# A change to a kernel

A Trainium2 kernel in raw Bass. Each change is traced through the code before it is run; then its result is given, and at the end why.

## The inputs

The reference program's inputs, by name, type and shape:

~~~text
L0_attn_x: float32 [2, 2048, 256]
L0_attn_means: float32 [8, 256]
L0_attn_prompt_weight: float32 [16, 256]
L0_attn_x_proj_weight: float32 [64, 256]
L0_attn_dt_projs_weight: float32 [256, 32]
L0_attn_dt_projs_bias: float32 [256]
L0_attn_A_logs: float32 [256, 16]
L0_attn_Ds: float32 [256]
L0_ffn_w_gate: float32 [256, 8]
L0_ffn_w1: float32 [8, 256, 512]
L0_ffn_w3: float32 [8, 256, 512]
L0_ffn_w2: float32 [8, 512, 256]
~~~

## The kernel

This version passes the check below. Parts that the changes do not touch are left out, as marked.

~~~python
from contextlib import ExitStack
import concourse.bass as bass
from concourse import mybir
F32 = mybir.dt.float32
U32 = mybir.dt.uint32
I32 = mybir.dt.int32
ALU = mybir.AluOpType
ACT = mybir.ActivationFunctionType
AX = mybir.AxisListType.X
P = 128
BATCH, LEN, D = 2, 2048, 256
TOK = BATCH * LEN
NT = TOK // P
KC = D // P
NB = 8
NS, DTR = 16, 32
NX = DTR + 2 * NS
E, H = 8, 512
HC = H // P
ROWW = D + 2
FT = (2 * TOK) // P + E - 1
FTP = FT + 1
CH = 512
NCH = TOK // CH
CPB = LEN // CH
TPC = CH // P
DG = 32
# ... lines 28 to 38 stand in the diff
            return ctx.enter_context(nc.sbuf_tensor(name, shape, dt))
        def sem(name):
# ... lines 41 to 43 left out
        xs_d = dram("xs_d", [TOK, ROWW])
        xe_d = dram("xe_d", [FTP * P, ROWW])
        bc_d = dram("bc_d", [NCH, 2 * NS, CH])
        dd_d = dram("dd_d", [NCH * D, 2 * CH])
        acc_d = dram("acc_d", [TOK, D])
        y_d = dram("y_d", [2 * TOK + 2 * P, D])
        ring = sb("ring", [P, RING, NH, CH])
        bc = sb("bc", [P, 2, 2, NH, CH])
        late = sb("late", [P, 2 * 2 * CH + 2 * TPC * D])
        dd = late[:, 0:2048].rearrange("p (s r c) -> p s r c", s=2, r=2)
        w1 = sb("w1", [P, E * KC * H])
        w3 = sb("w3", [P, E * KC * H])
        w2x = sb("w2x", [P, NT * ROWW])
        w2 = w2x[:, 0:E * HC * D]
        row = w2x[:, :].rearrange("p (t c) -> p t c", c=ROWW)
        row_u = row.bitcast(U32)
        ya = late[:, 2048:3072].rearrange("p (t c) -> p t c", t=TPC)
        yb = late[:, 3072:4096].rearrange("p (t c) -> p t c", t=TPC)
        idb = sb("idb", [P, TPC], U32)
        ids = sb("ids", [P, NT], U32)
        state = sb("state", [P, G * NH])
        keep = sb("keep", [P, NCH])
        aneg = sb("aneg", [P, G * NH])
        ident = sb("ident", [P, P])
        fold = sb("fold", [P, DG])
        y1 = sb("y1", [P, P])
        meta = sb("meta", [P, SPI, 2])
        etab = sb("etab", [1, FTP], I32)
        pool = sb("pool", [P, 5128])
        xr = pool[:, 0:512].rearrange("p (s c) -> p s c", s=2)
        xt = pool[:, 512:1024].rearrange("p (s c) -> p s c", s=2)
# ... lines 75 to 87 stand in the diff
        dtb = sb("dtb", [1, D])
        one_row = sb("one_row", [1, CH])
        cpT = sb("cpT", [NB, NX])
        lo_c = sb("lo_c", [NB, NCH])
        hi_c = sb("hi_c", [NB, NCH])
        prob2 = sb("prob2", [P, NT])
# ... lines 94 to 154 left out
        pnat = cut(D, NS)
        xpnat = cut(D, NX)
# ... lines 157 to 175 stand in the diff
        out_ready out_put ye_put0 ye_put1 yb_put parts_in0 parts_in1 parts_in2 parts_in3 parts_in4 parts_in5 parts_in6
        parts_in7""".split()
        S = {n: sem(n) for n in names}
# ... lines 179 to 182 left out
        def apart(eng):
            eng.sem_inc(S["passed"], 1)
        def unit_index(chunk, g):
            return chunk * G + g
        @block.sync
        def _(sp):
# ... lines 189 to 191 left out
            with sp.Fori(1, NCH // 2) as i:
                for h in range(2):
                    sp.wait_ge(x_sem[h], 16 * i)
                    apart(sp)
                    sp.dma_start(xin[:, bass.ds(8 * i + 4 * h, TPC), :],
                                 x_v[bass.ds(2 * i + h, 1), :, :, :].rearrange("o p j d -> (o p) j d")).then_inc(x_sem[h], 16)
            sp.wait_ge(S["pad_ready"], 3)
            for s in range(2):
                sp.dma_start(xe_d.rearrange("(t s p) c -> s p t c", p=P, s=2)[s],
                             pad[:, s:s + 1, :].to_broadcast([P, FTP // 2, ROWW])).then_inc(S["pad_put"], 16)
            with sp.Fori(0, E) as e:
# ... lines 203 to 226 stand in the diff
                    apart(sp)
                    sp.wait_ge(S["dbu_done"], 2 * (unit_index(c, g) - 1))
                apart(sp)
                for q in range(P // DG):
                    sp.dma_start(dd[DG * q:DG * q + DG, g % 2, :, :].rearrange("p k c -> p (k c)"),
                                 dd_d[bass.ds(unit_index(c, g) * DG, DG), :]).then_inc(dd_in[g % 2], 16)
            def load_bc(c, parity):
                for q in range(P // DG):
                    for r in range(2):
                        n = r * NS + NH * q
                        src = bc_d[bass.ds(c, 1), n:n + NH, :].rearrange("o n c -> o (n c)").to_broadcast([DG, NH * CH])
                        sp.dma_start(bc[DG * q:DG * q + DG, parity, r, :, :] if isinstance(parity, int) else
                                     bc[DG * q:DG * q + DG, bass.ds(parity, 1), r, :, :], src).then_inc(S["bc_in"], 16)
            def load_w2():
                sp.wait_ge(S["xe_put1"], 16 * NT)
                sp.wait_ge(S["xe_put2"], 16 * NT)
# ... lines 243 to 273 stand in the diff
                sp.dma_start(xr[:, parity, :], v[:, 0:D]).then_inc(xr_in[parity], 16)
                sp.dma_start(meta[:, slot, :], v[:, D:ROWW]).then_inc(xr_in[parity], 16)
# ... lines 276 to 304 stand in the diff
                             w1[:, TPC * D * q:TPC * D * q + TPC * D]).then_inc(S["out_put"], 16)
            sp.wait_ge(S["bc_in"], 128 * (NCH + 1))
            sp.wait_ge(S["out_put"], 16 * NCH)
        @block.gpsimd
        def _(po):
# ... lines 310 to 351 left out
            def put_expert(j, slot, parity):
                po.wait_ge(S["ye_done"], j + 2)
                apart(po)
                po.indirect_dma_start(y_d[:, :], bass.IndirectOffsetOnAxis(ap=meta.bitcast(U32)[:, slot, 0:1], axis=0),
                                      ye[:, parity, :], None).then_inc(S[f"ye_put{parity}"], 16)
            def add_scan(c, n):
                po.wait_ge(S["yb_done"], c + 1)
                apart(po)
                po.indirect_dma_start(acc_d[:, :], bass.IndirectOffsetOnAxis(ap=idb[:, n:n + 1], axis=0), yb[:, n, :], None,
# ... lines 361 to 382 stand in the diff
        @block.scalar
        def _(ac):
            n_const = 0
            for dst, src in ((mnat, means_in), (pnat, prompt_in), (xpnat, xproj_in),
# ... lines 387 to 408 left out
            with ac.Fori(0, NCH // 2) as i:
                for h in range(2):
# ... lines 411 to 415 left out
                    for k, src in enumerate((fa[h], fb[h])):
                        ac.copy(xnT[:, h, k, :], src[:, :]).then_inc(S["ln_ev"], 1)
            ac.wait_ge(S["sqrt_v"], 1)
            ac.activation(rn, var, ACT.Sqrt, scale=float(D)).then_inc(S["sqrt_done"], 1)
            ac.wait_ge(S["gap_ready"], 1)
            ac.activation(pr, pr, ACT.Exp).then_inc(S["exp_gap"], 1)
# ... lines 422 to 451 stand in the diff
                if not (isinstance(c, int) and c == 0 and g < RING):
                    ac.wait_ge(S["sum_done"], u - RING + 1)
                for n in range(NH):
                    ins = ac.activation(ring[:, g % RING, n, :], dd[:, g % 2, 0, :], ACT.Exp,
                                        scale=aneg[:, NH * g + n:NH * g + n + 1])
                ins.then_inc(S["exp_done"], 1)
            def take_y(c, g, last=False):
                u = unit_index(c, g)
                ac.wait_ge(S["ytr_done"], u + 1)
                if not last:
# ... lines 462 to 472 stand in the diff
                u = unit_index(c, g)
# ... lines 474 to 494 stand in the diff
            def tanh(j, parity):
                ac.wait_ge(S["a_done"], j + 1)
                ac.activation(sg[:, parity, :], fa[parity][:, :], ACT.Tanh, scale=0.5).then_inc(S["tanh_done"], 1)
            def evac_ht(j):
                ac.wait_ge(S["htr_done"], j + 1)
                ac.copy(ht, pt[:, :]).then_inc(S["ht_done"], 1)
            def evac_y(j, parity, slot, before):
                ac.wait_ge(S["w2_done"], j + 1)
                ac.wait_ge(S[f"ye_put{parity}"], before)
                ac.activation(ye[:, parity, :], py[:, 0:D], ACT.Copy, scale=meta[:, slot, 1:2]).then_inc(S["ye_done"], 1)
            ac.sem_inc(S["ye_done"], 1)
# ... lines 506 to 543 stand in the diff
            def link(ins, base=0):
                chained[0] += 1
                ins.then_inc(S["chain"], 1)
                ve.wait_ge(S["chain"], base + chained[0])
            ve.memset(pad[:, :, 0:D], 0.0).then_inc(S["pad_ready"], 1)
            ve.sem_inc(S["acc_ready"], 1)
# ... lines 550 to 673 left out
            with ve.Fori(0, NCH) as q:
                x_q = xin[:, bass.ds(TPC * q, TPC), :]
                ve.wait_ge(S["acc_ready"], q + 1)
                link(ve.tensor_tensor(skip, row[:, bass.ds(TPC * q, TPC), 0:D],
                                      dsb.rearrange("p (o d) -> p o d", o=1).to_broadcast([P, TPC, D]), ALU.mult), q)
# ... lines 679 to 703 stand in the diff
                for half2 in range(2):
                    b_rows = bc[:, parity, 0, 2 * half2:2 * half2 + 2, :] if isinstance(parity, int) else \
                        bc[:, bass.ds(parity, 1), 0, 2 * half2:2 * half2 + 2, :].rearrange("p o n c -> p (o n) c")
                    if not (isinstance(c, int) and c == 0 and g == 0 and half2 == 0):
# ... lines 708 to 714 left out
                    for m in range(2):
                        n = 2 * half2 + m
                        r = ring[:, g % RING, n, :]
                        ve.tensor_tensor_scan(r, r, pb[:, CH * m:CH * m + CH], state[:, NH * g + n:NH * g + n + 1],
                                              ALU.mult, ALU.add).then_inc(S["scan_done"], 1)
# ... lines 720 to 758 stand in the diff
                ve.tensor_tensor(a, a, b2, ALU.add).then_inc(S["out_ready"], 1)
        @block.tensor
        def _(pe):
# ... lines 762 to 764 left out
            for k in range(KC):
# ... lines 766 to 770 left out
                ins = pe.transpose(pt[0:DTR, 192 + P * k:192 + P * k + P], dtnat[:, k, :], ident[:, :])
# ... lines 772 to 777 left out
            def turn_tokens(q):
# ... lines 779 to 781 left out
                for t in range(TPC):
                    pe.wait_ge(S["ln_rows"], TPC * q + t + 1)
                    for k, dst in enumerate((fa[h], fb[h])):
                        ins = pe.transpose(dst[:, P * t:P * t + P], row[:, TPC * q + t, P * k:P * k + P], ident[:, :])
                ins.then_inc(S["ln_tr"], 1)
            turn_tokens(0)
            for q in range(NCH):
# ... lines 789 to 791 left out
                for t in range(TPC):
                    col = 16 * (TPC * q + t)
                    for k in range(KC):
                        ins = pe.matmul(py[:, col:col + 16], xnT[:, q % 2, k, P * t:P * t + P], wg[:, k, :],
                                        start=(k == 0), stop=(k == KC - 1))
                ins.then_inc(S["ln_mm"], 1)
            pe.wait_ge(S["masks_ready"], 1)
            pe.wait_ge(S["pool_const"], 2)
            masks = mk.rearrange("p a t k -> p (a t k)")
# ... lines 801 to 826 stand in the diff
                pe.wait_ge(S["hc_done"], u + 1)
                if not (isinstance(c, int) and c == 0 and g == 0):
# ... lines 829 to 835 stand in the diff
                u = unit_index(c, g)
# ... lines 837 to 854 stand in the diff
                    ins = pe.transpose(pt[:, P * k:P * k + P], xr[:, parity, P * k:P * k + P], ident[:, :])
                ins.then_inc(S["xtr_done"], 1)
            def expert_of(j):
                apart(pe)
# ... lines 859 to 865 stand in the diff
                    ins.then_inc(done, 1)
            def turn_h(j, parity):
                pe.wait_ge(S["silu_done"], j + 1)
                for k in range(HC):
                    ins = pe.transpose(pt[:, P * k:P * k + P], sg[:, parity, P * k:P * k + P], ident[:, :])
                ins.then_inc(S["htr_done"], 1)
            def down(j, e):
                pe.wait_ge(S["ht_done"], j + 1)
                for k in range(HC):
                    ins = pe.matmul(py[:, 0:D], ht[:, P * k:P * k + P],
                                    w2[:, bass.ds(e * (HC * D) + D * k, D)], start=(k == 0), stop=(k == HC - 1))
                ins.then_inc(S["w2_done"], 1)
            pe.wait_ge(S["pr_de"], KC * NCH)
            pe.wait_ge(S["pr_xd"], NCH)
            pe.wait_ge(S["w13_in"], 16 * 2 * E)
            turn_x(0, 0, 32)
# ... lines 882 to 923 stand in the diff
def kernel(**inputs):
    import numpy as _np
# ... lines 926 to 941 left out
~~~

## The check

Each version is built for the chip and then run in the instruction-level simulator with its race detector on. The run must end, and the outputs must be finite and agree with the reference within bounds. A version can fail by a data race, a semaphore race, a deadlock, NaN or inf, wrong values, a read of memory that it has not written, or a refusal by the build. The simulator fills memory that was never written with NaN and refuses most reads of bytes that still belong to an earlier tile.

## Change 1, to the kernel above

~~~diff
--- before.py
+++ after.py
@@ -28,11 +28,10 @@
 G = D // DG
 NH = 4
 RING = 4
-SPI = 10
-TURNS = NCH - 1
+SPI = G
+REST = range(SPI * NCH + 1, FT)
 EPS_LN, EPS_NORM = 1e-5, 1e-12
 BIG = 3.0e38
-UNIT_OF_STEP = {0: 0, 1: 1, 2: 2, 3: 3, 5: 4, 6: 5, 7: 6, 8: 7}
 def program(nc, x_in, means_in, prompt_in, xproj_in, dtw_in, dtb_in, alog_in, ds_in, gate_in, w1_in, w3_in, w2_in, out):
     with ExitStack() as ctx:
         def sb(name, shape, dt=F32):
@@ -75,13 +74,16 @@
         sg = pool[:, 1024:2048].rearrange("p (s c) -> p s c", s=2)
         ht = pool[:, 2048:2560]
         ye = pool[:, 2560:3072].rearrange("p (s c) -> p s c", s=2)
-        xsr = pool[:, 0:TPC * ROWW].rearrange("p (t c) -> p t c", c=ROWW)
-        ut = pool[:, 1032:2056].rearrange("p (k c) -> p k c", k=KC)
-        xd = pool[:, 2056:2568]
-        el = [pool[:, 2568:3080], late[:, 3072:3584]]
-        ddst = [pool[:, 3080:4104].rearrange("p (k c) -> p k c", k=2), pool[:, 4104:5128].rearrange("p (k c) -> p k c", k=2)]
+        flat = ring[:, :, :, :].rearrange("p a b c -> p (a b c)")
+        def prep_buffers(v, el1, osort):
+            return dict(xsr=v[:, 0:TPC * ROWW].rearrange("p (t c) -> p t c", c=ROWW),
+                        ut=v[:, 1032:2056].rearrange("p (k c) -> p k c", k=KC), xd=v[:, 2056:2568], el=[v[:, 2568:3080], el1],
+                        dd=[v[:, 3080 + 1024 * h:4104 + 1024 * h].rearrange("p (k c) -> p k c", k=2) for h in range(KC)],
+                        osort=osort)
+        osort0 = sb("osort0", [NB, CH])
+        prep = [prep_buffers(pool, late[:, 3072:3584], osort0[:, :]),
+                prep_buffers(flat, flat[:, 5128:5640], flat[0:NB, 5640:6152])]
         over = late[0:NB, 3584:4096]
-        osort = sb("osort", [NB, CH])[:, :]
         iota512 = sb("iota512", [NB, CH])
         xprojT = sb("xprojT", [P, KC, NX])
         dtwT = sb("dtwT", [DTR, D])
@@ -157,19 +159,23 @@
         dtnat = cut(KC * DTR).rearrange("p (k r) -> p k r", k=KC)
         mT = cut(KC * NB).rearrange("p (k r) -> p k r", k=KC)
         pT = cut(KC * NS).rearrange("p (k r) -> p k r", k=KC)
-        skip = pool[:, 0:TPC * D].rearrange("p (t c) -> p t c", c=D)
+        skip = pool[:, 5128 - TPC * D:5128].rearrange("p (t c) -> p t c", c=D)
         def ps(name, cols):
             return ctx.enter_context(nc.psum_tensor(name, [P, cols], F32))
         pb = ps("pb", 1024)
         fa = [ps("fa0", 512), ps("fa1", 512)]
         fb = [ps("fb0", 512), ps("fb1", 512)]
+        pz = fb[1]
         pt = ps("pt", 512)
         py = ps("py", 512)
+        rows_ps = [(fa[0][:, :], fb[0][:, :]), (pb[:, 0:512], pb[:, 512:1024])]
+        x_ps = [fa[1], py]
+        delta_ps = [fb[1], pt]
         names = """passed x_in0 x_in1 const_in pad_ready pad_put w13_in w2_in ln_stats ln_sd ln_rows ln_tr ln_ev
         ln_mm acc_ready acc_put pool_const dve_const small_tr small_cp cp_ready norm_sq norm_sqrt
         norm_ready sqrt_v sqrt_done chain masks_ready ranks_ready gap_ready exp_gap probs_ready pos_ready
         ffn_pos_ready pool_step xs_put0 xs_put1 xe_put1 xe_put2 aneg_exp
-        xs_in pr_tr pr_ut pr_os pr_x pr_xd pr_dp pr_ab pr_ex pr_ln pr_de pr_du bc_put dd_put0 dd_put1 pr_ids
+        xs_in0 xs_in1 pr_tr pr_ut pr_os pr_x pr_xd pr_dp pr_ab pr_ex pr_ln pr_de pr_du bc_put0 bc_put1 dd_put00 dd_put01 dd_put10 dd_put11 pr_ids pr_re
         bc_in dd_in0 dd_in1 exp_done dbu_done scan_done keep_done h_ready hc_done sum_done y1_done ytr_done
         ya_done yb_done idb_done
         xr_in0 xr_in1 xtr_done xt_done a_done b_done tanh_done s1_done silu_done htr_done ht_done w2_done ye_done
@@ -203,24 +209,23 @@
                 for w, src in ((w1, w1_in), (w3, w3_in)):
                     sp.dma_start(w[:, bass.ds(e * (KC * H), KC * H)].rearrange("p (k h) -> p k h", k=KC),
                                  src[bass.ds(e, 1), :, :].rearrange("o (k p) h -> (o p) k h", p=P)).then_inc(S["w13_in"], 16)
+            xs_v = xs_d.rearrange("(q j p) c -> q p j c", p=P, j=TPC)
+            def load_sorted(c):
+                sp.wait_ge(S[f"xs_put{c // CPB}"], 16 * NT // BATCH)
+                if c >= 2:
+                    sp.wait_ge(S["pr_tr"], c - 1)
+                    sp.wait_ge(S["pr_ids"], c - 1)
+                sp.dma_start(prep[c % 2]["xsr"], xs_v[c]).then_inc(S[f"xs_in{c % 2}"], 16)
+            load_sorted(0)
             acc_v = acc_d.rearrange("(q j p) d -> q p j d", p=P, j=TPC)
             for q in range(NCH):
                 sp.wait_ge(S["acc_ready"], q + 2)
                 sp.dma_start(acc_v[q], xin[:, TPC * q:TPC * q + TPC, :]).then_inc(S["acc_put"], 16)
-            xs_v = xs_d.rearrange("(q j p) c -> q p j c", p=P, j=TPC)
-            def load_sorted(c):
-                sp.wait_ge(S[f"xs_put{c // CPB}"], 16 * NT // BATCH)
-                if c == 0:
-                    sp.wait_ge(S["acc_ready"], NCH + 1)
-                else:
-                    sp.wait_ge(S["pr_tr"], c)
-                    sp.wait_ge(S["pr_ids"], c)
-                sp.dma_start(xsr, xs_v[c]).then_inc(S["xs_in"], 16)
             def store_dd(c):
                 for h in range(KC):
                     sp.wait_ge(S["pr_du"], KC * c + h + 1)
                     sp.dma_start(dd_d[D * c + P * h:D * c + P * h + P, :],
-                                 ddst[h].rearrange("p k c -> p (k c)")).then_inc(S[f"dd_put{h}"], 16)
+                                 prep[c % 2]["dd"][h].rearrange("p k c -> p (k c)")).then_inc(S[f"dd_put{c % 2}{h}"], 16)
             def load_dd(c, g):
                 if not (isinstance(c, int) and c == 0 and g < 2):
                     sp.wait_ge(S["exp_done"], unit_index(c, g) - 1)
@@ -243,31 +248,25 @@
                 for e in range(E):
                     sp.dma_start(w2[:, e * HC * D:(e + 1) * HC * D].rearrange("p (k d) -> p k d", k=HC),
                                  w2_in[e].rearrange("(k p) d -> p k d", p=P)).then_inc(S["w2_in"], 16)
-            load_sorted(0)
-            store_dd(0)
-            sp.wait_ge(S["dd_put0"], 16)
-            sp.wait_ge(S["dd_put1"], 16)
-            load_dd(0, 0)
-            sp.wait_ge(S["bc_put"], 16)
-            load_bc(0, 0)
-            load_dd(0, 1)
+            sp.wait_ge(S["acc_put"], 16 * NCH)
             load_sorted(1)
-            for k in range(G):
-                if 0 < k < G - 1:
-                    load_dd(0, k + 1)
-                if k + 2 < NCH:
-                    load_sorted(k + 2)
-                if k + 1 < NCH:
-                    store_dd(k + 1)
-                if k == 3:
-                    load_w2()
-                if k == 2:
-                    sp.wait_ge(S["bc_put"], 32)
-                    sp.wait_ge(S["bc_in"], 128)
-                    load_bc(1, 1)
-            sp.wait_ge(S["dd_put0"], 16 * NCH)
-            sp.wait_ge(S["dd_put1"], 16 * NCH)
-            sp.wait_ge(S["bc_put"], 16 * NCH)
+            for c in range(NCH):
+                if c + 2 < NCH:
+                    load_sorted(c + 2)
+                store_dd(c)
+                if c == 0:
+                    sp.wait_ge(S["bc_put0"], 16)
+                    load_bc(0, 0)
+                if c == 1:
+                    sp.wait_ge(S["dd_put00"], 16)
+                    sp.wait_ge(S["dd_put01"], 16)
+                    load_dd(0, 0)
+                    load_dd(0, 1)
+            load_w2()
+            for n in range(KC * 2):
+                sp.wait_ge(S[f"dd_put{n // 2}{n % 2}"], 16 * NCH // 2)
+            for n in range(2):
+                sp.wait_ge(S[f"bc_put{n}"], 16 * NCH // 2)
             xe_v = xe_d.rearrange("(t p) c -> t p c", p=P)
             def load_tile(j, parity, slot):
                 v = xe_v[bass.ds(j, 1), :, :].rearrange("o p c -> (o p) c")
@@ -276,29 +275,44 @@
             sp.wait_ge(S["pr_du"], KC * NCH)
             load_tile(0, 0, 0)
             load_tile(1, 1, 1)
-            with sp.Fori(0, TURNS) as i:
+            def turn(c):
                 for s in range(SPI):
-                    j = SPI * i + 1 + s
-                    k = UNIT_OF_STEP.get(s)
-                    if k is not None:
-                        load_dd(i + 1, k)
-                        if k == 3:
-                            sp.wait_ge(S["hc_done"], G * (i + 1))
+                    if not (isinstance(c, int) and s < 2):
+                        load_dd(c, s)
+                    if s == 3:
+                        if not isinstance(c, int):
+                            sp.wait_ge(S["hc_done"], G * c)
                             apart(sp)
-                            sp.wait_ge(S["bc_in"], 128 * (i + 2))
+                        sp.wait_ge(S["bc_in"], 128 * (c + 1))
+                        if not isinstance(c, int):
                             apart(sp)
-                            load_bc((i + 2) % NCH, i % 2)
+                        load_bc((c + 1) % NCH, (c + 1) % 2)
+                    j = SPI * c + 1 + s
                     sp.wait_ge(S["xtr_done"], j)
-                    apart(sp)
+                    if not isinstance(c, int):
+                        apart(sp)
                     load_tile(j + 1, s % 2, (s + 2) % SPI)
-            sp.wait_ge(S["w2_done"], FT)
+            turn(0)
+            with sp.Fori(1, NCH) as c:
+                turn(c)
+            for j in REST:
+                if j + 1 < FT:
+                    sp.wait_ge(S["xtr_done"], j)
+                    load_tile(j + 1, (j + 1) % 2, (j + 1) % SPI)
+            def load_part(dst, src):
+                for q in range(NCH):
+                    part = slice(TPC * D * q, TPC * D * q + TPC * D)
+                    sp.dma_start(dst[:, part], src.rearrange("(p r) d -> p (r d)", p=P)[:, part]).then_inc(S[f"parts_in{q}"], 16)
+            sp.wait_ge(S["sum_done"], G * NCH)
             sp.wait_ge(S["yb_put"], 16 * (TPC * NCH + 1))
+            load_part(flat, acc_d)
+            sp.wait_ge(S["b_done"], FT)
             sp.wait_ge(S["ye_put0"], 16 * ((FT + 1) // 2 + 1))
             sp.wait_ge(S["ye_put1"], 16 * (FT // 2 + 1))
             for q in range(NCH):
-                for dst, src in ((w1, acc_d), (w3, y_d[0:TOK, :]), (w2, y_d[TOK:2 * TOK, :])):
-                    sp.dma_start(dst[:, TPC * D * q:TPC * D * q + TPC * D],
-                                 src.rearrange("(p r) d -> p (r d)", p=P)[:, TPC * D * q:TPC * D * q + TPC * D]).then_inc(S[f"parts_in{q}"], 16)
+                part = slice(TPC * D * q, TPC * D * q + TPC * D)
+                for dst, src in ((w1, y_d[0:TOK, :]), (w3, y_d[TOK:2 * TOK, :])):
+                    sp.dma_start(dst[:, part], src.rearrange("(p r) d -> p (r d)", p=P)[:, part]).then_inc(S[f"parts_in{q}"], 16)
             for q in range(NCH):
                 sp.wait_ge(S["out_ready"], 2 * q + 2)
                 sp.dma_start(out.rearrange("b (p r) d -> (b p) (r d)", p=P // BATCH)[:, TPC * D * q:TPC * D * q + TPC * D],
@@ -361,22 +375,29 @@
                                       compute_op=ALU.add).then_inc(S["yb_put"], 16)
             po.wait_ge(S["acc_put"], 16 * NCH)
             po.wait_ge(S["yb_put"], 16)
-            with po.Fori(0, TURNS) as i:
+            def turn(c):
                 for s in range(SPI):
-                    k = UNIT_OF_STEP.get(s)
-                    if k is not None:
-                        u = unit_index(i + 1, k)
-                        po.wait_ge(S["h_ready"], u + 1)
+                    po.wait_ge(S["h_ready"], unit_index(c, s) + 1)
+                    if isinstance(c, int):
+                        c_rows = bc[:, 0, 1, :, :].rearrange("p n c -> p (n c)")
+                    else:
                         apart(po)
-                        c_rows = bc[:, bass.ds((i + 1) % 2, 1), 1, :, :].rearrange("p o n c -> p (o n c)")
-                        r = ring[:, k % RING, :, :].rearrange("p n c -> p (n c)")
-                        po.tensor_tensor(r, r, c_rows, ALU.mult).then_inc(S["hc_done"], 1)
-                        if k in (3, 4, 5, 6):
-                            add_scan(i, k - 3)
-                    put_expert(SPI * i + s, s, s % 2)
+                        c_rows = bc[:, bass.ds(c % 2, 1), 1, :, :].rearrange("p o n c -> p (o n c)")
+                    r = ring[:, s % RING, :, :].rearrange("p n c -> p (n c)")
+                    po.tensor_tensor(r, r, c_rows, ALU.mult).then_inc(S["hc_done"], 1)
+                    if s in (3, 4, 5, 6) and not isinstance(c, int):
+                        add_scan(c - 1, s - 3)
+                    put_expert(SPI * c + s, s, s % 2)
+            turn(0)
+            with po.Fori(1, NCH) as c:
+                turn(c)
+            for j in REST:
+                put_expert(j - 1, (j - 1) % SPI, (j - 1) % 2)
+                if 3 <= j - REST[0]:
+                    add_scan(NCH - 1, j - REST[0] - 3)
+            for n in range(len(REST) - 3, TPC):
+                add_scan(NCH - 1, n)
             put_expert(FT - 1, (FT - 1) % SPI, (FT - 1) % 2)
-            for n in range(TPC):
-                add_scan(NCH - 1, n)
             po.wait_ge(S["yb_put"], 16 * (TPC * NCH + 1))
             po.wait_ge(S["ye_put0"], 16 * ((FT + 1) // 2 + 1))
             po.wait_ge(S["ye_put1"], 16 * (FT // 2 + 1))
@@ -422,30 +443,35 @@
             ac.activation(aneg[:, :], aneg[:, :], ACT.Exp).then_inc(S["aneg_exp"], 1)
             def take_u(c):
                 ac.wait_ge(S["pr_tr"], c + 1)
-                if c:
-                    ac.wait_ge(S["pr_x"], c)
-                    ac.wait_ge(S["pr_du"], KC * c)
+                if c >= 2:
+                    ac.wait_ge(S["pr_x"], c - 1)
+                    ac.wait_ge(S["pr_du"], KC * (c - 1))
                 for k in range(KC):
-                    ac.copy(ut[:, k, :], (fa[0], fb[0])[k][:, :]).then_inc(S["pr_ut"], 1)
-            def prepare(c):
+                    ac.copy(prep[c % 2]["ut"][:, k, :], rows_ps[c % 2][k]).then_inc(S["pr_ut"], 1)
+            def take_x(c):
+                xd = prep[c % 2]["xd"]
                 ac.wait_ge(S["pr_x"], c + 1)
-                if c:
-                    ac.wait_ge(S["bc_put"], 16 * c)
-                    ac.wait_ge(S["pr_dp"], KC * c)
-                ac.copy(xd[0:NX, :], fa[1][0:NX, :]).then_inc(S["pr_xd"], 1)
+                if c >= 2:
+                    ac.wait_ge(S[f"bc_put{c % 2}"], 16 * (c // 2))
+                    ac.wait_ge(S["pr_dp"], KC * (c - 1))
+                ac.copy(xd[0:NX, :], x_ps[c % 2][0:NX, :]).then_inc(S["pr_xd"], 1)
                 ac.wait_ge(S["pr_xd"], c + 1)
-                ac.dma_start(bc_d[c], xd[DTR:NX, :]).then_inc(S["bc_put"], 16)
+                ac.dma_start(bc_d[c], xd[DTR:NX, :]).then_inc(S[f"bc_put{c % 2}"], 16)
+            def softplus_abs(c):
                 for h in range(KC):
                     ac.wait_ge(S["pr_dp"], KC * c + h + 1)
-                    if c:
-                        ac.wait_ge(S["pr_de"], KC * (c - 1) + h + 1)
-                    ac.activation(el[h], (fb[1], pt)[h][:, :], ACT.Abs).then_inc(S["pr_ab"], 1)
+                    if c >= 2:
+                        ac.wait_ge(S["pr_de"], KC * (c - 2) + h + 1)
+                    ac.activation(prep[c % 2]["el"][h], delta_ps[h][:, :], ACT.Abs).then_inc(S["pr_ab"], 1)
+            def softplus_ln(c):
                 for h in range(KC):
+                    e = prep[c % 2]["el"][h]
                     ac.wait_ge(S["pr_ab"], KC * c + h + 1)
-                    ac.activation(el[h], el[h], ACT.Exp, scale=-1.0).then_inc(S["pr_ex"], 1)
+                    ac.activation(e, e, ACT.Exp, scale=-1.0).then_inc(S["pr_ex"], 1)
                 for h in range(KC):
+                    e = prep[c % 2]["el"][h]
                     ac.wait_ge(S["pr_ex"], KC * c + h + 1)
-                    ac.activation(el[h], el[h], ACT.Ln, bias=1.0).then_inc(S["pr_ln"], 1)
+                    ac.activation(e, e, ACT.Ln, bias=1.0).then_inc(S["pr_ln"], 1)
             def exps(c, g):
                 u = unit_index(c, g)
                 ac.wait_ge(dd_in[g % 2], 64 * (c * (G // 2) + g // 2 + 1))
@@ -462,11 +488,11 @@
                     ac.wait_ge(S["sum_done"], u + 2)
                 if g == 0 and not (isinstance(c, int) and c == 0):
                     ac.wait_ge(S["yb_done"], c)
-                ac.copy(ya[:, :, DG * g:DG * g + DG], py[:, 384:512].rearrange("p (j d) -> p j d", j=TPC)).then_inc(S["ya_done"], 1)
+                ac.copy(ya[:, :, DG * g:DG * g + DG], pz[:, 384:512].rearrange("p (j d) -> p j d", j=TPC)).then_inc(S["ya_done"], 1)
             def hand_over(c):
                 ac.wait_ge(S["ya_done"], G * (c + 1))
                 ac.wait_ge(S["yb_put"], 64 * c + 16)
-                ac.copy(idb[:, :], ids[:, bass.ds(c * TPC, TPC)]).then_inc(S["idb_done"], 1)
+                ac.copy(idb[:, :], ids[:, c * TPC:c * TPC + TPC] if isinstance(c, int) else ids[:, bass.ds(c * TPC, TPC)]).then_inc(S["idb_done"], 1)
                 ac.wait_ge(S["idb_done"], c + 1)
                 ac.copy(yb[:, :, :].rearrange("p t c -> p (t c)"), ya[:, :, :].rearrange("p t c -> p (t c)")).then_inc(S["yb_done"], 1)
             def take_sum(c, g):
@@ -474,21 +500,17 @@
                 ac.wait_ge(S["sum_done"], u + 1)
                 if not (isinstance(c, int) and c == 0 and g == 0):
                     ac.wait_ge(S["ytr_done"], u)
-                ac.copy(y1[:, :], py[:, 256:384]).then_inc(S["y1_done"], 1)
+                ac.copy(y1[:, :], pz[:, 256:384]).then_inc(S["y1_done"], 1)
             take_u(0)
-            prepare(0)
+            take_x(0)
+            for c in range(NCH):
+                if c + 1 < NCH:
+                    take_u(c + 1)
+                softplus_abs(c)
+                if c + 1 < NCH:
+                    take_x(c + 1)
+                softplus_ln(c)
             ac.wait_ge(S["aneg_exp"], 2)
-            ac.wait_ge(S["acc_put"], 16 * NCH)
-            for k in range(G):
-                if k + 1 < NCH:
-                    take_u(k + 1)
-                exps(0, k)
-                if k >= 3:
-                    take_y(0, k - 3)
-                if k >= 2:
-                    take_sum(0, k - 2)
-                if k + 1 < NCH:
-                    prepare(k + 1)
             def evac_xt(j, parity):
                 ac.wait_ge(S["xtr_done"], j + 1)
                 ac.copy(xt[:, parity, :], pt[:, 0:D]).then_inc(S["xt_done"], 1)
@@ -506,38 +528,46 @@
             evac_xt(0, 0)
             tanh(0, 0)
             evac_xt(1, 1)
-            with ac.Fori(0, TURNS) as i:
-                c = i + 1
+            for h in range(KC):
+                ac.wait_ge(S[f"dd_put1{h}"], 16 * NCH // 2)
+            def take_units(c, k):
+                if k >= 3:
+                    take_y(c, k - 3)
+                elif not (isinstance(c, int) and c == 0):
+                    take_y(c - 1, k + G - 3, last=(isinstance(c, int) and k == 2))
+                if k >= 2:
+                    if not (isinstance(c, int) and c == NCH):
+                        take_sum(c, k - 2)
+                elif not (isinstance(c, int) and c == 0):
+                    take_sum(c - 1, k + G - 2)
+            def turn(c):
                 for s in range(SPI):
-                    j = SPI * i + 1 + s
-                    k = UNIT_OF_STEP.get(s)
+                    j = SPI * c + 1 + s
                     tanh(j, (s + 1) % 2)
                     evac_ht(j - 1)
-                    if k is not None:
-                        if k >= 3:
-                            take_y(c, k - 3)
-                        else:
-                            take_y(i, k + G - 3)
-                        if k >= 2:
-                            take_sum(c, k - 2)
-                        else:
-                            take_sum(i, k + G - 2)
+                    take_units(c, s)
                     ac.wait_ge(S["b_done"], j)
                     evac_xt(j + 1, s % 2)
-                    if k is not None:
-                        exps(c, k)
-                    if k == 2:
-                        hand_over(i)
-                    evac_y(j - 1, s % 2, s, 16 * (SPI // 2 * i + s // 2 + 1))
+                    exps(c, s)
+                    if s == 2 and not isinstance(c, int):
+                        hand_over(c - 1)
+                    evac_y(j - 1, s % 2, s, 16 * (SPI // 2 * c + s // 2 + 1))
+            turn(0)
+            with ac.Fori(1, NCH) as c:
+                turn(c)
+            for j in REST:
+                tanh(j, j % 2)
+                evac_ht(j - 1)
+                if j - REST[0] < 3:
+                    take_units(NCH, j - REST[0])
+                if j + 1 < FT:
+                    ac.wait_ge(S["b_done"], j)
+                    evac_xt(j + 1, (j + 1) % 2)
+                if j - REST[0] == 2:
+                    hand_over(NCH - 1)
+                evac_y(j - 1, (j - 1) % 2, (j - 1) % SPI, 16 * ((j - 1) // 2 + 1))
             evac_ht(FT - 1)
             evac_y(FT - 1, (FT - 1) % 2, (FT - 1) % SPI, 16 * ((FT - 1) // 2 + 1))
-            c = NCH - 1
-            take_y(c, G - 3)
-            take_sum(c, G - 2)
-            take_y(c, G - 2)
-            take_sum(c, G - 1)
-            take_y(c, G - 1, last=True)
-            hand_over(c)
         @block.vector
         def _(ve):
             chained = [0]
@@ -679,25 +709,33 @@
                 ve.tensor_tensor(x_q, x_q, skip, ALU.add).then_inc(S["acc_ready"], 1)
             assert chained[0] - before_acc == 1
             chained[0] = before_acc + NCH
+            ve.wait_ge(S["acc_ready"], NCH + 1)
             ve.wait_ge(S["aneg_exp"], 1)
             ve.tensor_scalar(aneg[:, :], aneg[:, :], -1.0, None, ALU.mult).then_inc(S["aneg_exp"], 1)
             def cluster_rows(c):
-                if c:
-                    ve.wait_ge(S["pr_x"], c)
+                if c >= 2:
+                    ve.wait_ge(S["pr_x"], c - 1)
+                osort = prep[c % 2]["osort"]
                 link(ve.tensor_scalar(over, iota512[:, :], hi_c[:, c:c + 1], None, ALU.is_ge))
                 ve.scalar_tensor_tensor(osort, iota512[:, :], lo_c[:, c:c + 1], over, ALU.is_ge, ALU.subtract).then_inc(S["pr_os"], 1)
             def prepare(c):
-                ve.wait_ge(S["xs_in"], 16 * (c + 1))
-                ve.tensor_copy(ids[:, TPC * c:TPC * c + TPC], xsr.bitcast(U32)[:, :, D]).then_inc(S["pr_ids"], 1)
+                ve.wait_ge(S[f"xs_in{c % 2}"], 16 * (c // 2 + 1))
+                buf = prep[c % 2]
+                ve.tensor_copy(ids[:, TPC * c:TPC * c + TPC], buf["xsr"].bitcast(U32)[:, :, D]).then_inc(S["pr_ids"], 1)
+                for h in range(KC):
+                    ve.wait_ge(S["pr_ab"], KC * c + h + 1)
+                    if c >= 2:
+                        ve.wait_ge(S[f"dd_put{c % 2}{h}"], 16 * (c // 2))
+                    ve.tensor_scalar(buf["dd"][h][:, 0, :], delta_ps[h][:, :], 0.0, None, ALU.max).then_inc(S["pr_re"], 1)
                 for h in range(KC):
                     n = KC * c + h
+                    delta, du = buf["dd"][h][:, 0, :], buf["dd"][h][:, 1, :]
                     ve.wait_ge(S["pr_ln"], n + 1)
-                    if c:
-                        ve.wait_ge(S[f"dd_put{h}"], 16 * c)
-                    ve.scalar_tensor_tensor(ddst[h][:, 0, :], (fb[1], pt)[h][:, :], 0.0, el[h], ALU.max, ALU.add).then_inc(S["pr_de"], 1)
+                    ve.wait_ge(S["pr_re"], n + 1)
+                    ve.tensor_tensor(delta, delta, buf["el"][h], ALU.add).then_inc(S["pr_de"], 1)
                     ve.wait_ge(S["pr_de"], n + 1)
                     ve.wait_ge(S["pr_ut"], KC * (c + 1))
-                    ve.tensor_tensor(ddst[h][:, 1, :], ddst[h][:, 0, :], ut[:, h, :], ALU.mult).then_inc(S["pr_du"], 1)
+                    ve.tensor_tensor(du, delta, buf["ut"][:, h, :], ALU.mult).then_inc(S["pr_du"], 1)
             def unit(c, g, parity):
                 u = unit_index(c, g)
                 ve.wait_ge(dd_in[g % 2], 64 * (c * (G // 2) + g // 2 + 1))
@@ -720,39 +758,34 @@
                 ve.wait_ge(S["scan_done"], 4 * u + 4)
                 ve.tensor_copy(state[:, NH * g:NH * g + NH], ring[:, g % RING, :, CH - 1]).then_inc(S["h_ready"], 1)
             cluster_rows(0)
-            prepare(0)
-            ve.wait_ge(S["bc_in"], 128)
-            ve.wait_ge(S["aneg_exp"], 2)
-            for k in range(G):
-                if k + 1 < NCH:
-                    cluster_rows(k + 1)
-                unit(0, k, 0)
-                r = ring[:, k % RING, :, :].rearrange("p n c -> p (n c)")
-                ve.wait_ge(S["h_ready"], k + 1)
-                ve.tensor_tensor(r, r, bc[:, 0, 1, :, :].rearrange("p n c -> p (n c)"), ALU.mult).then_inc(S["hc_done"], 1)
-                if k + 1 < NCH:
-                    prepare(k + 1)
+            for c in range(NCH):
+                if c + 1 < NCH:
+                    cluster_rows(c + 1)
+                prepare(c)
             def silu(j, parity):
                 ve.wait_ge(S["tanh_done"], j + 1)
                 s = sg[:, parity, :]
                 ve.scalar_tensor_tensor(s, s, 1.0, fa[parity][:, :], ALU.add, ALU.mult).then_inc(S["s1_done"], 1)
                 ve.wait_ge(S["s1_done"], j + 1)
                 ve.wait_ge(S["b_done"], j + 1)
-                ve.scalar_tensor_tensor(s, s, 0.5, fb[parity][:, :], ALU.mult, ALU.mult).then_inc(S["silu_done"], 1)
+                ve.scalar_tensor_tensor(s, s, 0.5, fb[0][:, :], ALU.mult, ALU.mult).then_inc(S["silu_done"], 1)
             silu(0, 0)
-            with ve.Fori(0, TURNS) as i:
-                c = i + 1
-                ve.wait_ge(S["h_ready"], G * c)
-                ve.tensor_scalar(state[:, :], state[:, :], keep[:, bass.ds(c, 1)], None, ALU.mult).then_inc(S["keep_done"], 1)
-                ve.wait_ge(S["keep_done"], c)
+            def turn(c):
+                if not isinstance(c, int):
+                    ve.wait_ge(S["h_ready"], G * c)
+                    ve.tensor_scalar(state[:, :], state[:, :], keep[:, bass.ds(c, 1)], None, ALU.mult).then_inc(S["keep_done"], 1)
+                    ve.wait_ge(S["keep_done"], c)
                 ve.wait_ge(S["bc_in"], 128 * (c + 1))
                 for s in range(SPI):
-                    silu(SPI * i + 1 + s, (s + 1) % 2)
-                    k = UNIT_OF_STEP.get(s)
-                    if k is not None:
-                        unit(c, k, (i + 1) % 2)
+                    silu(SPI * c + 1 + s, (s + 1) % 2)
+                    unit(c, s, c % 2)
+            turn(0)
+            with ve.Fori(1, NCH) as c:
+                turn(c)
+            for j in REST:
+                silu(j, j % 2)
             for q in range(NCH):
-                a, b1, b2 = [w[:, TPC * D * q:TPC * D * q + TPC * D] for w in (w1, w3, w2)]
+                a, b1, b2 = [w[:, TPC * D * q:TPC * D * q + TPC * D] for w in (w1, w3, flat)]
                 ve.wait_ge(S[f"parts_in{q}"], 48)
                 ve.tensor_tensor(a, a, b1, ALU.add).then_inc(S["out_ready"], 1)
                 ve.wait_ge(S["out_ready"], 2 * q + 1)
@@ -801,26 +834,34 @@
             pe.matmul(pb[:, 0:512], tri, masks, start=True, stop=True)
             pe.matmul(pb[:, 512:1024], ones[:, 0:P], masks, start=True, stop=True).then_inc(S["ranks_ready"], 1)
             def turn_rows(c):
-                pe.wait_ge(S["xs_in"], 16 * (c + 1))
-                pe.wait_ge(S["pr_ut"], KC * c) if c else pe.wait_ge(S["ln_ev"], 2 * NCH)
+                pe.wait_ge(S[f"xs_in{c % 2}"], 16 * (c // 2 + 1))
+                if c == 0:
+                    pe.wait_ge(S["ln_ev"], 2 * NCH)
+                elif c == 1:
+                    pe.wait_ge(S["ffn_pos_ready"], 1)
+                else:
+                    pe.wait_ge(S["pr_ut"], KC * (c - 1))
                 for t in range(TPC):
                     for k in range(KC):
-                        ins = pe.transpose((fa[0], fb[0])[k][:, P * t:P * t + P], xsr[:, t, P * k:P * k + P], ident[:, :])
+                        ins = pe.transpose(rows_ps[c % 2][k][:, P * t:P * t + P], prep[c % 2]["xsr"][:, t, P * k:P * k + P],
+                                           ident[:, :])
                 ins.then_inc(S["pr_tr"], 1)
-            def prepare(c):
+            def project(c):
+                buf = prep[c % 2]
                 pe.wait_ge(S["pr_ut"], KC * (c + 1))
                 pe.wait_ge(S["pr_os"], c + 1)
-                if c:
-                    pe.wait_ge(S["pr_xd"], c)
+                if c >= 2:
+                    pe.wait_ge(S["pr_xd"], c - 1)
+                x_out = x_ps[c % 2][0:NX, :]
                 for k in range(KC):
-                    pe.matmul(fa[1][0:NX, :], xprojT[:, k, :], ut[:, k, :], start=(k == 0), stop=False)
-                pe.matmul(fa[1][0:NX, :], cpT[:, :], osort, start=False, stop=True).then_inc(S["pr_x"], 1)
+                    pe.matmul(x_out, xprojT[:, k, :], buf["ut"][:, k, :], start=(k == 0), stop=False)
+                pe.matmul(x_out, cpT[:, :], buf["osort"], start=False, stop=True).then_inc(S["pr_x"], 1)
                 pe.wait_ge(S["pr_xd"], c + 1)
                 for h in range(KC):
                     if c:
-                        pe.wait_ge(S["pr_de"], KC * (c - 1) + h + 1)
-                    dst = (fb[1], pt)[h]
-                    pe.matmul(dst[:, :], dtwT[:, P * h:P * h + P], xd[0:DTR, :], start=True, stop=False)
+                        pe.wait_ge(S["pr_re"], KC * (c - 1) + h + 1)
+                    dst = delta_ps[h]
+                    pe.matmul(dst[:, :], dtwT[:, P * h:P * h + P], buf["xd"][0:DTR, :], start=True, stop=False)
                     pe.matmul(dst[:, :], dtb[:, P * h:P * h + P], one_row[:, :], start=False, stop=True).then_inc(S["pr_dp"], 1)
             def fold_states(c, g):
                 u = unit_index(c, g)
@@ -829,7 +870,7 @@
                     pe.wait_ge(S["y1_done"], u)
                 for n in range(NH):
                     for q in range(TPC):
-                        ins = pe.matmul(py[DG * q:DG * q + DG, 256:384], fold[:, :], ring[:, g % RING, n, P * q:P * q + P],
+                        ins = pe.matmul(pz[DG * q:DG * q + DG, 256:384], fold[:, :], ring[:, g % RING, n, P * q:P * q + P],
                                         start=(n == 0), stop=(n == NH - 1), tile_position=(0, DG * q))
                 ins.then_inc(S["sum_done"], 1)
             def turn_y(c, g):
@@ -837,18 +878,12 @@
                 pe.wait_ge(S["y1_done"], u + 1)
                 if not (isinstance(c, int) and c == 0 and g == 0):
                     pe.wait_ge(S["ya_done"], u)
-                pe.transpose(py[:, 384:512], y1[:, :], ident[:, :]).then_inc(S["ytr_done"], 1)
+                pe.transpose(pz[:, 384:512], y1[:, :], ident[:, :]).then_inc(S["ytr_done"], 1)
             turn_rows(0)
-            prepare(0)
-            for k in range(G):
-                if k + 1 < NCH:
-                    turn_rows(k + 1)
-                if k >= 3:
-                    turn_y(0, k - 3)
-                if k >= 2:
-                    fold_states(0, k - 2)
-                if k + 1 < NCH:
-                    prepare(k + 1)
+            for c in range(NCH):
+                if c + 1 < NCH:
+                    turn_rows(c + 1)
+                project(c)
             def turn_x(j, parity, landed):
                 pe.wait_ge(xr_in[parity], landed)
                 for k in range(KC):
@@ -859,7 +894,9 @@
                 return pe.value_load(etab[0:1, bass.ds(j, 1)], min_val=0, max_val=E - 1)
             def up(j, parity, e):
                 pe.wait_ge(S["xt_done"], j + 1)
-                for w, dst, done in ((w1, fa[parity], S["a_done"]), (w3, fb[parity], S["b_done"])):
+                for w, dst, done in ((w1, fa[parity], S["a_done"]), (w3, fb[0], S["b_done"])):
+                    if w is w3 and not (isinstance(j, int) and j == 0):
+                        pe.wait_ge(S["silu_done"], j)
                     for k in range(KC):
                         ins = pe.matmul(dst[:, :], xt[:, parity, P * k:P * k + P],
                                         w[:, bass.ds(e * (KC * H) + H * k, H)], start=(k == 0), stop=(k == KC - 1))
@@ -882,42 +919,49 @@
             up(0, 0, expert_of(0))
             turn_x(1, 1, 32)
             pe.wait_ge(S["w2_in"], 16 * E)
-            with pe.Fori(0, TURNS) as i:
-                c = i + 1
+            def fold_units(c, k):
+                if k >= 3:
+                    turn_y(c, k - 3)
+                elif not (isinstance(c, int) and c == 0):
+                    turn_y(c - 1, k + G - 3)
+                if k >= 2:
+                    if not (isinstance(c, int) and c == NCH):
+                        fold_states(c, k - 2)
+                elif not (isinstance(c, int) and c == 0):
+                    fold_states(c - 1, k + G - 2)
+            def turn(c):
+                e_down, e_up = expert_of(SPI * c), expert_of(SPI * c + 1)
                 for s in range(SPI):
-                    j = SPI * i + 1 + s
-                    k = UNIT_OF_STEP.get(s)
-                    e_up, e_down = expert_of(j), expert_of(j - 1)
+                    j = SPI * c + 1 + s
                     up(j, (s + 1) % 2, e_up)
                     turn_h(j - 1, s % 2)
+                    fold_units(c, s)
+                    pe.wait_ge(S["ht_done"], j)
+                    turn_x(j + 1, s % 2, 32 * (SPI // 2 * c + (s + 2) // 2 + 1))
+                    e_next = expert_of(j + 1) if s + 1 < SPI else None
                     pe.wait_ge(S["ye_done"], j)
-                    if k is not None:
-                        if k >= 3:
-                            turn_y(c, k - 3)
-                        else:
-                            turn_y(i, k + G - 3)
-                        if k >= 2:
-                            fold_states(c, k - 2)
-                        else:
-                            fold_states(i, k + G - 2)
+                    down(j - 1, e_down)
+                    e_down, e_up = e_up, e_next
+            turn(0)
+            with pe.Fori(1, NCH) as c:
+                turn(c)
+            e_down = expert_of(REST[0] - 1)
+            for j in REST:
+                e_up = expert_of(j)
+                up(j, j % 2, e_up)
+                turn_h(j - 1, (j - 1) % 2)
+                if j - REST[0] < 3:
+                    fold_units(NCH, j - REST[0])
+                if j + 1 < FT:
                     pe.wait_ge(S["ht_done"], j)
-                    turn_x(j + 1, s % 2, 32 * (SPI // 2 * i + (s + 2) // 2 + 1))
-                    if k is not None:
-                        pe.wait_ge(S["ya_done"], unit_index(c, k) - 2)
-                        pe.wait_ge(S["y1_done"], unit_index(c, k) - 1)
-                    down(j - 1, e_down)
-            pe.wait_ge(S["xt_done"], FT + 1)
-            e_last = expert_of(FT - 1)
+                    turn_x(j + 1, (j + 1) % 2, 32 * ((j + 1) // 2 + 1))
+                pe.wait_ge(S["ye_done"], j)
+                down(j - 1, e_down)
+                e_down = e_up
+            pe.wait_ge(S["ht_done"], FT - 1)
             turn_h(FT - 1, (FT - 1) % 2)
             pe.wait_ge(S["ye_done"], FT)
-            down(FT - 1, e_last)
-            c = NCH - 1
-            pe.wait_ge(S["ye_done"], FT + 1)
-            turn_y(c, G - 3)
-            fold_states(c, G - 2)
-            turn_y(c, G - 2)
-            fold_states(c, G - 1)
-            turn_y(c, G - 1)
+            down(FT - 1, e_down)
 _INS = ["L0_attn_x", "L0_attn_means", "L0_attn_prompt_weight", "L0_attn_x_proj_weight", "L0_attn_dt_projs_weight",
         "L0_attn_dt_projs_bias", "L0_attn_A_logs", "L0_attn_Ds", "L0_ffn_w_gate", "L0_ffn_w1", "L0_ffn_w3", "L0_ffn_w2"]
 _OUTS = [((BATCH, LEN, D), "float32")]
~~~

### Trace

1. Hunks in order.
- Constants: SPI becomes G = 8; REST = range(65, 71), FT = 71.
- Buffers: two prep sets; set 0 in `pool`, `late[3072:3584]`, `osort0`; set 1 in `flat`, a view of `ring`.
- `skip` moves to pool[4104:5128]; PSUM names `pz` = fb1, `rows_ps`, `x_ps`, `delta_ps`; semaphores split by parity; `pr_re` new.
- SP: `load_sorted(0)` before the acc stores; new prep loop, `turn`, REST, final loads into flat, w1, w3.
- Pool: `turn(0)` now does chunk 0's C product.
- ACT: prep in four functions; y copies from `pz`.
- DVE: relu split off; `silu` reads fb[0].
- PE: prep by parity; folds into `pz`; w3 matmul into fb[0].

2. Early `load_sorted(0)` writes pool[0:1032]; `skip` is now at 4104 and up, no overlap. `skip` overlaps set 0's dd[1], which DVE writes after `ve.wait_ge(S["acc_ready"], NCH + 1)`; that line closes it. Where `xin`, `xnT`, `mk` and the `cut` tensors live is left out. `load_sorted(1)` writes flat after `acc_put` ≥ 128, which covers the acc stores of `xin`.

3. Prep PSUM. `turn_rows(1)` writes pb after `ffn_pos_ready`; its increment is left out. `project(1)` writes py, earlier holding the gate matmuls; it waits `pr_os` ≥ 2, issued by DVE after the gating section. x_ps reuse waits `pr_xd` ≥ c-1. delta_ps[h] for chunk c waits `pr_re` ≥ 2(c-1)+h+1; that relu waited `pr_ab`, so ACT's Abs read is also finished, and ACT and DVE never read that bank together. rows_ps reuse waits `pr_ut` ≥ 2(c-1). The PSUM operand of `tensor_scalar` is single and legal on DVE.

4. Prep SBUF. xsr reload waits `pr_tr`, `pr_ids` ≥ c-1 (chunk c-2). ut waits `pr_x`, `pr_du` for c-2; xd waits `bc_put` of its parity and `pr_dp` ≥ 2(c-1); el waits `pr_de` for c-2; dd waits `dd_put` 16*(c//2). Each of the prep semaphores `xs_in`, `bc_put` and `dd_put` has one transfer in flight. `over`: the write in `cluster_rows(c+1)` follows the reading `scalar_tensor_tensor` of chunk c. For c=0 the two calls are adjacent on DVE: read of `over`, then `ve.tensor_scalar(over, ...)` with no wait (c = 1 < 2). In the old code `cluster_rows(1)` came after `prepare(0)`, whose waits followed `pr_x`, hence `pr_os` ≥ 1, plus `ve.wait_ge(S["pr_x"], c)`. Now `cluster_rows(0)` is followed directly by `cluster_rows(1)`, which skips the wait. For c=2: wait `pr_x` ≥ 1 covers `pr_os` ≥ 1 only, but `prepare(0)` needs `pr_ln`... ACT's `softplus_ln(0)` follows `take_x(1)`, which waits `pr_x` ≥ 2, hence `pr_os` ≥ 2; later trips close. Chunk 1 stays open: a write-after-read on `over` between consecutive DVE instructions with no semaphore. The Trainium skill, "VectorE: DVE Perf Modes", says the per-op drain is a start gap and no visibility fence, and measures stale same-engine read-after-write; for write-after-read it does not say. The passing code has a relevant sequence in `unit`, but its waits are left out; the acc loop guards its own `skip` rewrite with `ve.wait_ge(S["acc_ready"], q + 1)`, a same-engine write-after-read wait that `link` would not otherwise need. That shows the kernel treats this pair as needing a semaphore. No printed line orders the `over` pair.

5. Deadlock in prep. PE: turn_rows(1) before project(0); ACT: take_u(1) before softplus_abs(0); SP's `load_sorted(1)` waits `acc_put`, independent. take_x(1) needs project(1), needing `pr_os` 2 and `pr_ut` 4, both earlier. project(1)'s delta waits `pr_re` from prepare(0), needing only `pr_ab`. SP `load_sorted(2)` waits `pr_ids` ≥ 1, from prepare(0). No cycle.

6. `ring` after use as set 1. ACT's first `exps` follows `dd_put1h` ≥ 64; those stores follow `pr_du` 16, so ut, el, dd reads are done; xd's DMA read `bc_put1` of chunk 7 reads flat[2056:2568], ring slot 1. ACT waits `bc_put1` only to 48 itself. `tanh(0)` follows `up(0)`, `turn_x(0)`, `xr_in`, and SP's `load_tile(0)`, which follows `bc_put1` ≥ 64. Ordered. xsr reads: `pr_ids` 8 precedes `pr_du` 16 only by DVE order plus later waits on later instructions; the same chain served before for pool. osort read by `pr_x` 8, which precedes `pr_xd`. `load_dd(0, ·)` writes late[0:2048], clear of el1 at 3072; earlier users of `late` are left out.

7. Main loop banks. fb[0]: `up(j)` w3 waits `silu_done` ≥ j, closing the read by silu(j-1). `up(0)` into fa0, fb0: last prep readers were take_u(6), covered by `pr_de` 16. fa[(s+1)%2] for j: readers were silu(j-2), waited by `turn_h(j-2)`. pz: fold_states(u) writes 256:384 after `y1_done` ≥ u; turn_y(u-1) just before waits `ya_done` ≥ u-1. ACT's take_y(u-1) waits `sum_done` ≥ u+1, then take_sum(u). Next turn_y(u) waits `y1_done` ≥ u+1. First fold (u=0, s=2): pz last read by relu, done. py: `down(j-1)` waits `ye_done` ≥ j. pt: `turn_h(j-1)` after `up(j)` waited `xt_done` ≥ j+1; turn_x waits `ht_done`. Banks close.

8. pb in `unit(0,0)`: last read by take_u(7), whose `pr_ut` DVE waited. `meta` slot (s+2)%8 for tile j+1 = 8c+s+2 matches (j+1)%8; overwriting tile j-7's slot waits `xtr_done` ≥ j, after down(j-3) waited `ye_done`, which followed `ye_put` waits for tiles well past j-7.

9. Counts. `bc_in`: 1 + 8 loads = 128·9, matching the final wait. load_bc(1,1) waits `bc_in` ≥ 128. Pool's C rows wait `h_ready`, after DVE's `bc_in` wait. Tail: REST index 0,1,2 give take_y(7,5..7), last at k=2; take_sum(7,6..7); add_scan 0..2 in REST, n = 3 after. ye_put: tiles 0..70, 36 even and 35 odd, plus the preset. Final flat load waits `sum_done` ≥ 64; state copies precede `hc_done`. w1/w3 wait `b_done` 71. parts_in 48 each. `take_y` at g=0, c=0 writes ya, clear of el. `hand_over(0)` writes yb over el1 and `over`, long finished. In `take_units(NCH, ·)` c-1 = 7 is an int, waits `yb_done` only for g = 0. `aneg_exp` wait stays on ACT.

10. Weighing. Counts, banks and cycles close on printed lines. The one open pair is step 4: DVE reads `over` in `cluster_rows(0)` and rewrites it in `cluster_rows(1)` with no wait, present on every schedule and met at the start of prep. It is a same-engine write-after-read, and whether the detector counts queue order for it is not stated; the kernel's own guard on `skip` suggests it does not, though the `pr_ids` chain of step 6 shows some reliance on DVE order. The forecast is a data race on `over`, with a pass the next likeliest.

Verdict before the run: it fails with a data race (chance of passing: 36 in 100).

### Result

The version failed with a data race.

~~~text
RaceCondition: Single-core race (core 0)
WRITE(late) without proper synchronization with prior op READ(late) which is DVE instruction #255, but this WRITE is only synchronized with DVE instructions through #254.
Prior Instruction I-2492 : DVE TensorScalarPtr wait:S[chain]>=130 out=[dt.float32@osort0_set:[[512, 8], [1, 512]]] in=[dt.float32@iota512_set:[[512, 8], [1, 512]], dt.float32@lo_c_set:[[8, 8], [1, 1]], dt.float32@late_set+3584:[[4096, 8], [1, 512]]] op0=AluOpType.is_ge reverse0=False op1=AluOpType.subtract reverse1=False apply_transpose=False is_tensor_scalar_addr=False is_scalar_tensor_tensor=True is_tensor_tensor_scan=False negate_second_output=False  update:S[pr_os]++1
Current Instruction I-2493 : DVE TensorScalarPtr out=[dt.float32@late_set+3584:[[4096, 8], [1, 512]]] in=[dt.float32@iota512_set:[[512, 8], [1, 512]], dt.float32@hi_c_set+1:[[8, 8], [1, 1]]] op0=AluOpType.is_ge reverse0=False op1=AluOpType.bypass reverse1=False apply_transpose=False is_tensor_scalar_addr=False is_scalar_tensor_tensor=False is_tensor_tensor_scan=False negate_second_output=False  update:S[chain]++1
~~~

## Trying a fix

Step 4 found this fault. The READ(late) is I-2492, DVE #255, the `scalar_tensor_tensor` of `cluster_rows(0)`; the WRITE is I-2493, the `over` write of `cluster_rows(1)`, covered only through #254. I-2492 increments `pr_os`, so that write has to wait for `pr_os` >= c.

~~~diff
--- before.py
+++ after.py
@@ -716,4 +716,6 @@
                 if c >= 2:
                     ve.wait_ge(S["pr_x"], c - 1)
+                if c:
+                    ve.wait_ge(S["pr_os"], c)
                 osort = prep[c % 2]["osort"]
                 link(ve.tensor_scalar(over, iota512[:, :], hi_c[:, c:c + 1], None, ALU.is_ge))
~~~

Each call increments `pr_os` once, so count c means that the previous call has read `over`. The counted increments come earlier on the same queue and the next one follows the wait, so neither a deadlock nor a semaphore race arises. The chance is held down by what the stop at I-2493 hid: reuse of `ring` as a prep set, the early `load_sorted(0)`, and the rebuilt turns, whose neighbours are partly left out. Chance of passing: 73 in 100.

The patched version failed with a data race.

~~~text
RaceCondition: Single-core race (core 0)
WRITE(ring) without proper synchronization with prior op READ(ring) that updates acc_put to 96, but this WRITE only waited on acc_put >= 0. The prior op is SDMA packets on HWDGE queue of SP (qSPDynamicHW) engines 0,1,2,3,4,5,6,7,8,9,10,11,12,13,14,15 (#32 on engine 0).
Prior Instruction I-134 :  SP DMACopy wait:S[acc_ready]>=7 out=[dt.float32@acc_d_set+655360:[[256, 128], [32768, 4], [1, 256]]] in=[dt.float32@ring_set+5120:[[8192, 128], [256, 4], [1, 256]]] queue=qSPDynamicHW mode=Copy oob_is_err=True cce_op=AluOpType.bypass single_packet=False ant_dge_precooked=True  update:S[acc_put]+=16
[cut]
~~~

### A second try, on top of the first

The race on `over` is gone; one that it hid now shows. I-134, SP's acc store q = 5 (`acc_ready` >= 7, `acc_put` to 96), reads ring columns 5120 to 6143, the old `xin`. The current instruction is cut; the likely writer is DVE's `osort` write in `cluster_rows(1)`. Change 1 put that tile at flat[0:NB, 5640:6152], and DVE had waited only for `acc_ready`, which is before the stores finish: hence `acc_put` >= 0. The tile also crosses the q = 6 range. DVE therefore has to wait for `acc_put` >= 16 * NCH = 128 before the first use of set 1. The wait belongs in `cluster_rows(1)`: the other set 1 writes follow `load_sorted(1)`, which SP issues after that same count, through `xs_in1`, `pr_tr` and `pr_x`.

~~~diff
--- before.py
+++ after.py
@@ -718,4 +718,6 @@
                 if c:
                     ve.wait_ge(S["pr_os"], c)
+                if c == 1:
+                    ve.wait_ge(S["acc_put"], 16 * NCH)
                 osort = prep[c % 2]["osort"]
                 link(ve.tensor_scalar(over, iota512[:, :], hi_c[:, c:c + 1], None, ALU.is_ge))
~~~

All eight stores have landed at 128, so no read of `xin` is left under `osort`, and later chunks inherit the order on DVE. DVE has already raised `acc_ready` to 9, which is all that the last store needs, and SP's earlier `load_sorted(0)` is one that `prepare(0)` needs anyway, so no cycle forms. No further `acc_put` increment is printed. The remaining risk is the rebuilt main loop and tail, not yet reached by a run. Chance of passing: 73 in 100.

The patched version passed the check.

The pass bears out both waits, and that DVE's `osort` write was the writer the second try could only call likely; the last patch was not run on a chip. It cures both faults. The `acc_put` wait gives up DVE's overlap of `cluster_rows(1)` and of the `ids` copy in `prepare(0)` with the acc stores. No run tested the `acc_put` hunk without the `pr_os` one.

## Why change 1 failed

The rule of the first fault comes from its message: a DVE write must be ordered by a wait or an explicit drain after an earlier DVE instruction's read of the same bytes, even though both are on the same engine. Before the change `ve.wait_ge(S["pr_x"], c)` protected `over`, because the matmul that increments `pr_x` waits for `pr_os` ≥ c. `link` waits after the write, so it does not order that write after the earlier read.

The second rule: a compute engine may rewrite a buffer that a DMA reads only once it knows that read complete, here by the full completion count, and this holds for every compute engine that writes there. Before the change `osort` was a tile of its own, so it needed no such wait. The stores share one semaphore and each may spread over several DMA engines, so only the full total shows that they have finished.

The Trainium skill, "VectorE: DVE Perf Modes", measures stale same-engine read-after-write. The `over` pair is a write-after-read that the detector reports; no run printed here shows wrong values from it on a chip.

The trace in hindsight. Step 4 decided the first fault: it found the adjacent calls and the skipped `pr_x` wait. Step 8 is false in its count, though its conclusion holds: `xtr_done` ≥ j comes from `turn_x(j-1)`, which stands before `down(j-3)` and after `down(j-4)`. That `down` waited `ye_done` ≥ j-3, which is `evac_y(j-5)`, and its `ye_put` wait covers tile j-7 exactly, not tiles well past it. The result settles the doubt in step 10: the detector does not count DVE queue order for write-after-read.

Steps 2 and 3 rested on left-out lines (placement of `xin`, the increment of `ffn_pos_ready`), as did step 4's remark on `unit`. The inference from the `skip` guard was indirect but pointed the right way. Step 2 checked only the `load_sorted(1)` write into `flat` against the acc stores and missed DVE's write of set 1's `osort`. The first try showed that race, and the patched version adds the `acc_put` wait before that write. Step 10 is therefore false where it calls the `over` pair the one open pair.

To carry over. When a change double-buffers a stage and relaxes its waits from c to c - 1, list every scratch buffer of that stage that stayed single and check that its rewrite still waits on the last read. This includes two adjacent instructions on one engine, and the first trips where the guarded wait is skipped. Where the second set reuses another tensor's memory, check the first write by each engine against that tensor's last readers, DMAs included.
